# A change to a kernel

A Trainium2 kernel in raw Bass. Each change is traced through the code before it is run; then its result is given, and at the end why.

## The inputs

The reference program's inputs, by name, type and shape:

~~~text
x: float32 [4, 256, 512]
ctx_4096: float32 [4, 1601, 512]
mask_BxSxS2_ff0: float32 [4, 256, 1601]
L0_xattn_wq: float32 [512, 4096]
L0_xattn_wk: float32 [512, 1024]
L0_xattn_wv: float32 [512, 1024]
L0_xattn_wo: float32 [4096, 512]
L0_ffn_gate: float32 [8, 16]
L0_ffn_kernel: float32 [512, 512]
L0_ffn_bias: float32 [512]
L0_ffn_lora_A: float32 [16, 32, 512]
L0_ffn_lora_B: float32 [16, 512, 32]
L0_ffn_lora_A_shared: float32 [32, 512]
L0_ffn_lora_B_shared: float32 [512, 32]
~~~

## The kernel

This version passes the check below. Parts that the changes do not touch are left out, as marked.

~~~python
from contextlib import ExitStack
import concourse.bass as bass
import concourse.mybir as mybir
from concourse.alu_op_type import AluOpType as ALU
F32 = mybir.dt.float32
F32R = mybir.dt.float32r
ACT = mybir.ActivationFunctionType
AX = mybir.AxisListType
P = 128
BATCH, SQ, DM = 4, 256, 512
SK = 1601
HEADS, KVH, DH = 32, 8, 128
HPG = HEADS // KVH
DC = DM // P
QT = SQ // P
NT = BATCH * QT
HW = HPG * P
SKP = SK + 1
KTILES = -(-SK // P)
KREM = SK - (KTILES - 1) * P
KCH = [(0, 402, 402), (402, 400, 400), (802, 400, 400), (1202, 400, 399)]
NCH = len(KCH)
SCH = HPG * NCH
PARTS = [(0, 0), (0, 1), (1, 0)]
RING = 3
TV, TH = -(-KTILES // 4), KTILES + 1
TG = TV + 2 * TH
LORAS, RANK = 16, 32
EPS = 1e-5
# ... lines 30 to 34 left out
    PAIRS = KVH // 2
    with ExitStack() as ctx:
        sb = lambda name, shape, dt=F32: ctx.enter_context(nc.sbuf_tensor(name, shape, dt))
        ps = lambda name: ctx.enter_context(nc.psum_tensor(name, [P, 512], F32))
        ident = sb("q_ident", [P, P])
        xt = sb("q_x", [P, NT, DM])
        xn = sb("q_norm", [P, NT, DM])
        stats = sb("q_stats", [P, NT, 6])
        mean_var = sb("q_mean_var", [P, NT, 2])
        var_eps = sb("q_var_eps", [P, NT])
        minus_half = sb("q_minus_half", [P, NT])
        rstd = sb("q_rstd", [P, NT])
        cos_t = sb("q_cos", [P, 512])
        sin_t = sb("q_sin", [P, 512])
        xT_hl = sb("q_xT_hl", [P, 2, DC, NT * P], F32R)
        w_raw = sb("q_w_raw", [P, 2, DC, HW])
        w_hl = sb("q_w_hl", [P, 2, 2, DC, HW], F32R)
# ... lines 52 to 56 left out
        x_in, tab_in = sem("q_x_in"), sem("q_tab_in")
        w_in = [sem(f"q_w_in{i}") for i in range(2)]
        ident_set, ident_done, half_set = sem("q_ident_set"), sem("q_ident_done"), sem("q_half_set")
        stat_done, aggr_done, veps_done = sem("q_stat_done"), sem("q_aggr_done"), sem("q_veps_done")
        rstd_done, xn_done = sem("q_rstd_done"), sem("q_xn_done")
        t_filled, t_hi, t_lo = sem("q_t_filled"), sem("q_t_hi"), sem("q_t_lo")
        w_hi, w_lo = sem("q_w_hi"), sem("q_w_lo")
# ... lines 64 to 68 left out
        block = ctx.enter_context(nc.Block())
        @block.sync
        def _(sp):
            sp.dma_start(xt[:, :, :], x.rearrange("b (t p) d -> p (b t) d", p=P)).then_inc(x_in, 16)
            sp.dma_start(cos_t[:, :], cos_q).then_inc(tab_in, 16)
            sp.dma_start(sin_t[:, :], sin_q).then_inc(tab_in, 16)
            for s in range(2):
                sp.dma_start(w_raw[:, s, :, :], wq_v[:, :, s * HW:(s + 1) * HW]).then_inc(w_in[s], 16)
            def store(group, s):
                sp.wait_ge(q_lo, (group + 1) * CH + LO_CREDIT)
                sp.dma_start(q_scratch[bass.ds(group, 1), :, :, :].rearrange("o n p w -> p (o n) w").bitcast(F32),
                             q_out[:, s, :, :, :].rearrange("p n h w -> p n (h w)").bitcast(F32)).then_inc(q_stored[s], 16)
            with sp.Fori(0, PAIRS - 1) as pair:
                for s in range(2):
                    group = pair * 2 + s
                    sp.wait_ge(w_lo, group + 1)
                    sp.dma_start(w_raw[:, s, :, :], wq_v[:, :, bass.ds((group + 2) * HW, HW)]).then_inc(w_in[s], 16)
                    store(group, s)
            for s in range(2):
                store(KVH - 2 + s, s)
            for s in range(2):
                sp.wait_ge(q_stored[s], 16 * (PAIRS + 1))
# ... lines 91 to 123 left out
        def _(act):
            for s in range(2):
                act.sem_inc(q_stored[s], 16)
            def weights_hi(group, s, turn):
                act.wait_ge(w_in[s], 16 * (turn + 1))
                act.wait_ge(q_filled, (group - 1) * CH + FILLED_CREDIT)
                act.activation(w_hl[:, s, 0, :, :], w_raw[:, s, :, :], ACT.Copy).then_inc(w_hi, 1)
            def queries_hi(pair, s, last=False):
                group = pair * 2 + s
                act.wait_ge(q_stored[s], 16 * (pair + 1))
                for c in range(CH):
                    hh, tc = divmod(c, 2)
                    if c == CH // 2 and not last:
                        weights_hi(group + 1, 1 - s, pair + s)
                    act.wait_ge(q_sum, group * CH + c + 1)
                    act.activation(q_out[:, s, tc * 4:tc * 4 + 4, 0, hh * P:(hh + 1) * P],
                                   rot[:, c % 2, :].rearrange("p (n q) -> p n q", q=P), ACT.Copy).then_inc(q_hi, 1)
            weights_hi(0, 0, 0)
            for n in range(NT):
                act.wait_ge(t_filled, n + 1)
                act.activation(xT_hl[:, 0, :, n * P:(n + 1) * P],
                               t_bank[n % 2][:, :].rearrange("p (c q) -> p c q", q=P), ACT.Copy).then_inc(t_hi, 1)
            with act.Fori(0, PAIRS - 1) as pair:
                for s in range(2):
                    queries_hi(pair, s)
            queries_hi(PAIRS - 1, 0)
            queries_hi(PAIRS - 1, 1, last=True)
# ... lines 151 to 185 left out
        def _(pe):
            pe.sem_inc(q_filled, FILLED_CREDIT)
            pe.wait_ge(ident_done, 1)
            for n in range(NT):
                pe.wait_ge(xn_done, n + 1)
                if n >= 2:
                    pe.wait_ge(t_lo, n - 1)
                for c in range(DC):
                    last = pe.transpose(t_bank[n % 2][:, c * P:(c + 1) * P], xn[:, n, c * P:(c + 1) * P], ident[:, :])
                last.then_inc(t_filled, 1)
            pe.wait_ge(t_lo, NT)
            with pe.Fori(0, PAIRS) as pair:
                for s in range(2):
                    group = pair * 2 + s
                    pe.wait_ge(w_lo, group + 1)
                    for c in range(CH):
                        hh, tc = divmod(c, 2)
                        bank = q_bank[c % 4]
                        pe.wait_ge(q_mul, group * CH + c - 3 + MUL_CREDIT)
                        steps = [(a, b, k) for a, b in PARTS for k in range(DC)]
                        for a, b, k in steps:
                            last = pe.matmul(bank[:, :], w_hl[:, s, a, k, hh * P:(hh + 1) * P],
                                             xT_hl[:, b, k, tc * 512:(tc + 1) * 512],
                                             start=(a, b, k) == steps[0], stop=(a, b, k) == steps[-1])
                        last.then_inc(q_filled, 1)
def attention_stage(nc, sem, ctx_t, mask, wk, wv, cos_k, sin_k, q_scratch, o_scratch):
    with ExitStack() as ctx:
        sb = lambda name, shape, dt=F32: ctx.enter_context(nc.sbuf_tensor(name, shape, dt))
        ps = lambda name: ctx.enter_context(nc.psum_tensor(name, [P, 512], F32))
        ident = sb("a_ident", [P, P])
# ... lines 216 to 220 left out
        w_raw = sb("a_w_raw", [P, DC, DH])
# ... lines 222 to 244 left out
        ident_set, ident_done = sem("a_ident_set"), sem("a_ident_done")
# ... lines 246 to 250 left out
        w_in = sem("a_w_in")
        wk_hi, wk_lo, wv_hi, wv_lo = sem("a_wk_hi"), sem("a_wk_lo"), sem("a_wv_hi"), sem("a_wv_lo")
        p_filled, vT_done = sem("a_p_filled"), sem("a_vT_done")
        k_mul, k_sum, k_hi, k_lo = sem("a_k_mul"), sem("a_k_sum"), sem("a_k_hi"), sem("a_k_lo")
# ... lines 255 to 263 left out
        VOFF = [TV, 0]
# ... lines 265 to 269 left out
        EXP_PARTS = [(0, 802), (802, SK)]
# ... lines 271 to 291 left out
        block = ctx.enter_context(nc.Block())
        @block.sync
        def _(sp):
# ... lines 295 to 299 left out
            def load_w(w, g):
                sp.dma_start(w_raw[:, :, :], w.rearrange("(c p) n -> p c n", p=P)[:, :, bass.ds(g * DH, DH)]).then_inc(w_in, 16)
# ... lines 302 to 326 left out
            def head(b, g, hg, kind):
                T = t_base(hg)
# ... lines 329 to 361 left out
        def _(pool):
# ... lines 363 to 387 left out
            def head(b, g, hg, kind):
                T = t_base(hg)
# ... lines 390 to 401 left out
        def _(act):
# ... lines 403 to 411 left out
            def high(n, T, t, i):
                act.wait_ge(t_filled, T + i + 1)
                bank, j = t_bank[i % RING], i - VOFF[t]
                if j < -1:
                    act.activation(v_hl[:, 0, 4 * i:4 * i + 4, :], bank[:, :].rearrange("p (j d) -> p j d", d=DH),
                                   ACT.Copy).then_inc(t_hi, 1)
                elif j == -1:
                    act.activation(v_hl[0:KREM, 0, KTILES - 1, :], bank[0:KREM, 0:DH], ACT.Copy).then_inc(t_hi, 1)
                elif j < KTILES:
                    if j >= RING:
                        act.wait_ge(pv_done, n * KTILES + j - RING + 1)
                    rows = key_rows(j)
                    act.activation(pT_hl[0:rows, j % RING, 0, :], bank[0:rows, :], ACT.Copy).then_inc(t_hi, 1)
                else:
                    act.activation(inv_rows[:, :], bank[:, :], ACT.Copy).then_inc(t_hi, 1)
            def half(n, T, t, more, next_b, done=0):
# ... lines 428 to 460 left out
            def head(b, g, hg, kind):
                T = t_base(hg)
# ... lines 463 to 470 left out
        def _(dve):
            def read_scores(n, t, k):
                u, c = divmod(k, NCH)
                start, _, width = KCH[c]
# ... lines 475 to 482 left out
            def context(b, q):
                c, start, real = piece(q)
                dve.wait_ge(ctx_hi, b * PIECES + q + 1)
                dve.tensor_tensor(out=ctxT_hl[:, 1, c, start:start + real], in0=ctx_raw[:, q % 2, 0:real],
                                  in1=ctxT_hl[:, 0, c, start:start + real].bitcast(F32), op=ALU.subtract).then_inc(ctx_lo, 1)
            def low(T, t, i):
                dve.wait_ge(t_hi, T + i + 1)
                bank, j = t_bank[i % RING], i - VOFF[t]
                if j < -1:
                    high, dst = v_hl[:, 0, 4 * i:4 * i + 4, :], v_hl[:, 1, 4 * i:4 * i + 4, :]
                    src = bank[:, :].rearrange("p (j d) -> p j d", d=DH)
                elif j == -1:
                    high, dst = (v_hl[0:KREM, h, KTILES - 1, :] for h in range(2))
                    src = bank[0:KREM, 0:DH]
                else:
                    high, dst = (pT_hl[0:key_rows(j), j % RING, h, :] for h in range(2))
                    src = bank[0:key_rows(j), :]
                dve.tensor_tensor(out=dst, in0=src, in1=high.bitcast(F32), op=ALU.subtract).then_inc(t_lo, 1)
            def half(n, T, t, more, hg, b, next_b, done=0):
                for i in range(done, 2):
                    low(T, t, i)
                if more:
                    dve.wait_ge(mask_in[1 - t], 16 * ((next_b if t == 1 and next_b is not None else b) + 1))
                for i in range(STEPS[t]):
# ... lines 507 to 511 left out
                    if t == 0 and next_b is not None and i < PIECES:
                        context(next_b, i)
                    if i == SUM_AT:
                        dve.wait_ge(exp_done, (n + 1) * HPG * 2)
                        dve.tensor_tensor(out=row_sum[:, :], in0=part_sum[:, t, :, 0], in1=part_sum[:, t, :, 1],
                                          op=ALU.add).then_inc(sum_done, 1)
# ... lines 518 to 524 left out
            def keys(hg, T=None):
                for c, (start, width, _) in enumerate(KCH):
                    i = hg * NCH + c
                    if c == NCH - 1 and T is not None:
                        low(T, 1, 0)
                        low(T, 1, 1)
                    bank, r = p_bank[c % 2], c % 2
                    dve.wait_ge(p_filled, hg * 2 * NCH + c + 1)
                    if T is not None or c >= 2:
                        dve.wait_ge(k_lo, i - 1)
                    cols = slice(start, start + width)
                    dve.tensor_tensor(out=rot[0:64, r, 0:width], in0=bank[64:128, 0:width], in1=sin_t[64:128, cols], op=ALU.mult)
                    dve.tensor_tensor(out=rot[64:128, r, 0:width], in0=bank[0:64, 0:width], in1=sin_t[0:64, cols], op=ALU.mult)
                    dve.tensor_tensor(out=straight[:, r, 0:width], in0=bank[:, 0:width], in1=cos_t[:, cols], op=ALU.mult).then_inc(k_mul, 1)
                    dve.wait_ge(k_mul, i + 1)
                    dve.tensor_tensor(out=rot[:, r, 0:width], in0=rot[:, r, 0:width], in1=straight[:, r, 0:width],
                                      op=ALU.add).then_inc(k_sum, 1)
            def prologue():
                dve.sem_inc(s_read, READ_CREDIT)
                dve.sem_inc(t_lo, TURN_CREDIT)
# ... lines 545 to 551 left out
            def head(b, g, hg, kind):
                T = t_base(hg)
                next_b = b + 1 if kind == "next batch" else None
                half(hg * 2, T, 0, True, hg, b, next_b)
                if kind != "end":
                    keys(hg + 1, T + TV + TH)
                half(hg * 2 + 1, T + TV + TH, 1, kind != "end", hg, b, next_b, done=2 if kind != "end" else 0)
            over_heads(dve, prologue, head)
        @block.tensor
        def _(pe):
            def project(w_hl, bank, start, width):
                steps = [(a, b, k) for a, b in PARTS for k in range(DC)]
                for a, b, k in steps:
                    last = pe.matmul(bank[:, 0:width], w_hl[:, a, k, :], ctxT_hl[:, b, k, start:start + width],
                                     start=(a, b, k) == steps[0], stop=(a, b, k) == steps[-1])
                last.then_inc(p_filled, 1)
            def keys(hg, b, T=None):
                pe.wait_ge(wk_lo, hg + 1)
                pe.wait_ge(ctx_lo, (b + 1) * PIECES)
                for c, (start, width, _) in enumerate(KCH):
                    if c == NCH - 1 and T is not None:
# ... lines 573 to 577 left out
            def values(hg):
                pe.wait_ge(wv_lo, hg + 1)
                for c, (start, width, _) in enumerate(KCH):
# ... lines 581 to 585 left out
            def scores(n, t, k):
                u, c = divmod(k, NCH)
                start, width, _ = KCH[c]
                pe.wait_ge(s_read, n * SCH + k - 1 + READ_CREDIT)
                for i, (a, b) in enumerate(PARTS):
                    last = pe.matmul(s_bank[k % 2][:, 0:width], qT_hl[:, t, a, u * P:(u + 1) * P],
                                     kT_hl[:, b, start:start + width], start=i == 0, stop=i == 2)
                last.then_inc(s_filled, 1)
            def fill(n, T, t, i, hg):
                pe.wait_ge(t_lo, T + max(0, i - RING + 1))
                bank, j = t_bank[i % RING], i - VOFF[t]
                if j < 0:
                    tiles = range(4 * i, min(4 * i + 4, KTILES))
                    pe.wait_ge(vT_done, hg * NCH + sum(start < (tiles[-1] + 1) * P for start, _, _ in KCH))
                    for v in tiles:
                        rows = key_rows(v)
                        last = pe.transpose(bank[0:rows, (v % 4) * P:(v % 4 + 1) * P], vT[:, v * P:v * P + rows], ident[:, :])
                elif j < KTILES:
                    if j == 0:
                        pe.wait_ge(exp_done, (n + 1) * HPG * 2)
                    rows = key_rows(j)
                    for u in range(HPG):
                        last = pe.transpose(bank[0:rows, u * P:(u + 1) * P], probs[:, t, u, j * P:j * P + rows], ident[:, :])
                else:
                    pe.wait_ge(wide_done, n + 1)
                    for u in range(HPG):
                        last = pe.transpose(bank[:, u * P:(u + 1) * P], inv_wide[:, u, :], ident[:, :])
                last.then_inc(t_filled, 1)
            def half(n, T, t, more, hg, done=0):
                for i in range(done, 2):
                    fill(n, T, t, i, hg)
                for i in range(STEPS[t]):
                    if i + 2 <= STEPS[t]:
                        fill(n, T, t, i + 2, hg)
                    if more:
                        for k in chunks_at[t][i]:
                            if k == 0:
                                pe.wait_ge(q_in[1 - t], 16 * (hg + 1 + t))
                            if t == 1 and k < NCH:
                                pe.wait_ge(k_lo, (hg + 1) * NCH + k + 1)
                            scores(n + 1, 1 - t, k)
                    j = i - VOFF[t]
                    if j >= 0:
                        rows = key_rows(j)
                        pe.wait_ge(t_lo, T + i + 1)
                        for p, (a, b) in enumerate(PARTS):
                            last = pe.matmul(o_bank[:, :], v_hl[0:rows, a, j, :], pT_hl[0:rows, j % RING, b, :],
                                             start=j == 0 and p == 0, stop=j == KTILES - 1 and p == 2)
                        last.then_inc(pv_done, 1)
            def prologue():
                pe.sem_inc(t_filled, TURN_CREDIT)
                pe.wait_ge(ident_done, 1)
                pe.wait_ge(pad_set, 1)
                keys(0, 0)
                pe.wait_ge(q_in[0], 16)
                pe.wait_ge(k_lo, NCH)
                for k in range(SCH):
                    scores(0, 0, k)
            def head(b, g, hg, kind):
                T = t_base(hg)
                values(hg)
                half(hg * 2, T, 0, True, hg)
                if kind != "end":
# ... lines 649 to 656 stand in the diff
        w_hl = sb("p_w_hl", [P, 2, 2, HPG, DM], F32R)
# ... lines 658 to 795 stand in the diff
        def _(pool):
            pool.memset(ident[:, :], 0.0).then_inc(ident_set, 1)
            pool.memset(minus_half[:, :], -0.5).then_inc(half_set, 1)
# ... lines 799 to 846 stand in the diff
                dve.tensor_copy(diag[rows, :], ident[rows, rows]).then_inc(diag_done, 1)
            dve.wait_ge(diag_done, APK)
            dve.wait_ge(gates_in, 16 * APK)
# ... lines 850 to 931 stand in the diff
        sem = lambda name: ctx.enter_context(nc.semaphore(name))
        q_scratch = nc.dram_tensor("q_scratch", (KVH, NT, P, 2 * HW), F32R, kind="Internal").ap()
# ... lines 934 to 942 stand in the diff
    angle = np.arange(SKP, dtype=f)[None, :] * inv_freq[:, None]
    cos, sin = np.cos(angle.astype(np.float64)), np.sin(angle.astype(np.float64))
    cos, sin = np.concatenate([cos, cos]), np.concatenate([sin, -sin])
    scale = 1.0 / np.sqrt(float(DH))
    q = lambda a: np.tile(a[:, :SQ] * scale, (1, 512 // SQ)).astype(f)
    return q(cos), q(sin), cos.astype(f), sin.astype(f)
_INS = ["x", "ctx_4096", "mask_BxSxS2_ff0", "L0_xattn_wq", "L0_xattn_wk", "L0_xattn_wv", "L0_xattn_wo",
        "L0_ffn_gate", "L0_ffn_kernel", "L0_ffn_bias", "L0_ffn_lora_A", "L0_ffn_lora_B",
        "L0_ffn_lora_A_shared", "L0_ffn_lora_B_shared"]
_TABLES = ["cos_q", "sin_q", "cos_k", "sin_k"]
def kernel(**inputs):
    import numpy as np
    import concourse.bacc as bacc
    from concourse.bass_utils import run_bass_kernel_spmd
    nc = bacc.Bacc("TRN2", target_bir_lowering=False, num_devices=1)
# ... lines 958 to 960 left out
    for name, a in named:
        arrays[f"in_{name}"] = a
        args.append(nc.dram_tensor(f"in_{name}", a.shape, mybir.dt.from_np(a.dtype), kind="ExternalInput").ap())
    args.append(nc.dram_tensor("out", (BATCH, SQ, DM), F32, kind="ExternalOutput").ap())
    program(nc, *args)
    r = run_bass_kernel_spmd(nc, [arrays], core_ids=[0])
    return r.results[0]["out"]
~~~

## The check

Each version is built for the chip and then run in the instruction-level simulator with its race detector on. The run must end, and the outputs must be finite and agree with the reference within bounds. A version can fail by a data race, a semaphore race, a deadlock, NaN or inf, wrong values, a read of memory that it has not written, or a refusal by the build. The simulator fills memory that was never written with NaN and refuses most reads of bytes that still belong to an earlier tile.

## Change 1, to the kernel above

~~~diff
--- before.py
+++ after.py
@@ -649,8 +649,12 @@
                     keys(hg + 1, b + 1 if kind == "next batch" else b, T + TV + TH)
                 half(hg * 2 + 1, T + TV + TH, 1, kind != "end", hg, done=2 if kind != "end" else 0)
             over_heads(pe, prologue, head)
-def projection_stage(nc, sem, x, wo, o_scratch, x2):
-    PAIRS = KVH // 2
+def output_stage(nc, sem, x, wo, kern, bias, gate_t, lora_a, lora_b_t, a_shared_t, b_shared_t, o_scratch, out):
+    NK = LORAS * RANK // P
+    APK = P // RANK
+    ORDER = [4, 5, 6, 7, 0, 1, 2, 3]
+    HALF = NT // 2
+    LAST = KVH - 1
     with ExitStack() as ctx:
         sb = lambda name, shape, dt=F32: ctx.enter_context(nc.sbuf_tensor(name, shape, dt))
         w_raw = sb("p_w_raw", [P, 2, HPG, DM])
@@ -658,138 +662,88 @@
         o_raw = sb("p_o_raw", [P, 2, NT, HW])
         o_hl = sb("p_o_hl", [P, 2, 2, NT, HW], F32R)
         xt = sb("p_x", [P, NT, DM])
+        ident = sb("p_ident", [P, P])
+        diag = sb("p_diag", [P, RANK])
+        bias_rows = sb("p_bias", [P, DM])
+        gates = sb("p_gates", [P, NK, NT])
+        G = sb("p_G", [P, NK, NT, RANK])
+        asT_raw = sb("p_asT_raw", [P, DC, RANK])
+        bsT_raw = sb("p_bsT_raw", [RANK, DM])
+        asT_hl = sb("p_asT_hl", [P, 2, DC, RANK], F32R)
+        bsT_hl = sb("p_bsT_hl", [RANK, 2, DM], F32R)
+        aT_hl = sb("p_aT_hl", [P, 2, DC, NT * RANK], F32R)
+        bT_hl = sb("p_bT_hl", [P, 2, 2, DM], F32R)
+        stats = sb("p_stats", [P, NT, 6])
+        mean_var = sb("p_mean_var", [P, NT, 2])
+        var_eps = sb("p_var_eps", [P, NT])
+        minus_half = sb("p_minus_half", [P, 1])
+        rstd = sb("p_rstd", [P, NT])
+        a_raw = o_raw[:, 1, 0:HALF, :]
+        bT_raw = o_raw[:, 1, HALF:NT, :]
+        xn = o_raw[:, 0, :, :]
+        y = o_raw[:, 1, :, :]
+        xT_hl = o_hl[:, 0, :, :, :]
+        k_hl = w_hl[:, 0, :, :, :]
+        ax_hl = w_hl[:, 1, :, 0:2, :]
+        axs_hl = w_hl[0:RANK, 1, :, 2:4, :]
         acc = [ctx.enter_context(nc.psum_tensor(f"p_acc{n}", [P, DM], F32)) for n in range(NT)]
-        x_in = sem("p_x_in")
+        x_in, bias_in, gates_in, lora_in = sem("p_x_in"), sem("p_bias_in"), sem("p_gates_in"), sem("p_lora_in")
         w_in = [sem(f"p_w_in{s}") for s in range(2)]
         o_in = [sem(f"p_o_in{s}") for s in range(2)]
+        shared_in = sem("p_shared_in")
+        ident_set, ident_done, half_set, zeroed = sem("p_ident_set"), sem("p_ident_done"), sem("p_half_set"), sem("p_zeroed")
+        diag_done, G_done = sem("p_diag_done"), sem("p_G_done")
+        shared_hi, shared_lo = sem("p_shared_hi"), sem("p_shared_lo")
+        lora_filled, lora_hi, lora_lo = sem("p_lora_filled"), sem("p_lora_hi"), sem("p_lora_lo")
         w_hi, w_lo, o_hi, o_lo = sem("p_w_hi"), sem("p_w_lo"), sem("p_o_hi"), sem("p_o_lo")
-        group_done = sem("p_group_done")
-        x2_done = sem("p_x2_done")
-        GROUP_CREDIT = 2
-        wo_v = wo.rearrange("(g h p) n -> g p h n", p=P, h=HPG)
+        tile_done = sem("p_tile_done")
+        x2_done, stat_done, aggr_done, veps_done = sem("p_x2_done"), sem("p_stat_done"), sem("p_aggr_done"), sem("p_veps_done")
+        rstd_done, xn_done, xb_done = sem("p_rstd_done"), sem("p_xn_done"), sem("p_xb_done")
+        xT_filled, xT_hi, xT_lo = sem("p_xT_filled"), sem("p_xT_hi"), sem("p_xT_lo")
+        ax_filled, ax_hi, ax_lo = sem("p_ax_filled"), sem("p_ax_hi"), sem("p_ax_lo")
+        y_filled, y_done, stored = sem("p_y_filled"), sem("p_y_done"), sem("p_stored")
+        def lora_fills():
+            for i in range(2):
+                yield acc[i][:, :].rearrange("p (c m) -> p c m", c=2), [aT_hl[:, h, 2 * i:2 * i + 2, :] for h in range(2)]
+            for i in range(2):
+                yield acc[2 + i][:, :], [bT_hl[:, h, i, :] for h in range(2)]
+        def ax_fills(half):
+            for q in range(APK):
+                rows, cols = slice(q * RANK, (q + 1) * RANK), slice(q * P, (q + 1) * P)
+                yield acc[0][rows, cols], [ax_hl[rows, h, half, cols] for h in range(2)]
+            yield acc[1][0:RANK, :], [axs_hl[:, h, half, :] for h in range(2)]
+        AX_PARTS = APK + 1
+        Y_BANK = [2, 3, 4, 5, 6, 7, 0, 1]
         block = ctx.enter_context(nc.Block())
         @block.sync
         def _(sp):
-            def load(group, s):
-                sp.dma_start(w_raw[:, s, :, :], wo_v[bass.ds(group, 1), :, :, :].rearrange("o p h n -> (o p) h n")).then_inc(w_in[s], 16)
+            def load_w(src, s):
+                sp.dma_start(w_raw[:, s, :, :], src).then_inc(w_in[s], 16)
+            def load_group(group, s):
+                load_w(wo.rearrange("(g h p) n -> g p h n", p=P, h=HPG)[bass.ds(group, 1), :, :, :].rearrange("o p h n -> (o p) h n"), s)
                 sp.dma_start(o_raw[:, s, :, :], o_scratch[bass.ds(group, 1), :, :, :].rearrange("o n p w -> p (o n) w")).then_inc(o_in[s], 16)
-            for s in range(2):
-                load(s, s)
-            sp.dma_start(xt[:, :, :], x.rearrange("b (t p) d -> p (b t) d", p=P)).then_inc(x_in, 16)
-            with sp.Fori(0, PAIRS - 1) as pair:
-                for s in range(2):
-                    group = pair * 2 + s
-                    sp.wait_ge(w_lo, group + 1)
-                    sp.wait_ge(o_lo, group + 1)
-                    load(group + 2, s)
-        @block.scalar
-        def _(act):
-            with act.Fori(0, PAIRS) as pair:
-                for s in range(2):
-                    group = pair * 2 + s
-                    act.wait_ge(group_done, group - 1 + GROUP_CREDIT)
-                    act.wait_ge(w_in[s], 16 * (pair + 1))
-                    act.activation(w_hl[:, s, 0, :, :], w_raw[:, s, :, :], ACT.Copy).then_inc(w_hi, 1)
-                    act.wait_ge(o_in[s], 16 * (pair + 1))
-                    act.activation(o_hl[:, s, 0, :, :], o_raw[:, s, :, :], ACT.Copy).then_inc(o_hi, 1)
-        @block.gpsimd
-        def _(pool):
-            with pool.Fori(0, PAIRS) as pair:
-                for s in range(2):
-                    pool.wait_ge(w_hi, pair * 2 + s + 1)
-                    pool.tensor_tensor(out=w_hl[:, s, 1, :, :], in0=w_raw[:, s, :, :],
-                                       in1=w_hl[:, s, 0, :, :].bitcast(F32), op=ALU.subtract).then_inc(w_lo, 1)
-        @block.vector
-        def _(dve):
-            with dve.Fori(0, PAIRS) as pair:
-                for s in range(2):
-                    dve.wait_ge(o_hi, pair * 2 + s + 1)
-                    dve.tensor_tensor(out=o_hl[:, s, 1, :, :], in0=o_raw[:, s, :, :],
-                                      in1=o_hl[:, s, 0, :, :].bitcast(F32), op=ALU.subtract).then_inc(o_lo, 1)
-            dve.wait_ge(x_in, 16)
-            dve.wait_ge(group_done, KVH + GROUP_CREDIT)
-            for n in range(NT):
-                dve.tensor_tensor(out=x2[:, n, :], in0=acc[n][:, :], in1=xt[:, n, :], op=ALU.add).then_inc(x2_done, 1)
-            dve.wait_ge(x2_done, NT)
-        @block.tensor
-        def _(pe):
-            pe.sem_inc(group_done, GROUP_CREDIT)
-            def group(pair, s, first=False, final=False):
-                pe.wait_ge(w_lo, pair * 2 + s + 1)
-                pe.wait_ge(o_lo, pair * 2 + s + 1)
-                for hh in range(HPG):
-                    for n in range(NT):
-                        for i, (a, b) in enumerate(PARTS):
-                            last = pe.matmul(acc[n][:, :], o_hl[:, s, a, n, hh * P:(hh + 1) * P], w_hl[:, s, b, hh, :],
-                                             start=first and hh == 0 and i == 0, stop=final and hh == HPG - 1 and i == 2)
-                last.then_inc(group_done, 1)
-            group(0, 0, first=True)
-            group(0, 1)
-            with pe.Fori(1, PAIRS - 1) as pair:
-                for s in range(2):
-                    group(pair, s)
-            group(PAIRS - 1, 0)
-            group(PAIRS - 1, 1, final=True)
-def dense_stage(nc, sem, kern, bias, gate_t, lora_a, lora_b_t, a_shared_t, b_shared_t, x2, out):
-    NK = LORAS * RANK // P
-    APK = P // RANK
-    with ExitStack() as ctx:
-        sb = lambda name, shape, dt=F32: ctx.enter_context(nc.sbuf_tensor(name, shape, dt))
-        ident = sb("d_ident", [P, P])
-        diag = sb("d_diag", [P, RANK])
-        k_raw = sb("d_k_raw", [P, DC, DM])
-        k_hl = sb("d_k_hl", [P, 2, DC, DM], F32R)
-        bias_rows = sb("d_bias", [P, DM])
-        x2_bias = sb("d_x2_bias", [P, NT, DM])
-        a_raw = sb("d_a_raw", [P, NK, DM])
-        asT_raw = sb("d_asT_raw", [P, DC, RANK])
-        bsT_raw = sb("d_bsT_raw", [RANK, DM])
-        gates = sb("d_gates", [P, NK, NT])
-        G = sb("d_G", [P, NK, NT, RANK])
-        bT = sb("d_bT", [P, NK, DM])
-        asT_hl = sb("d_asT_hl", [P, 2, DC, RANK], F32R)
-        bs_hl = sb("d_bs_hl", [RANK, 2, DM], F32R)
-        aT_hl = sb("d_aT_hl", [P, 2, DC, NT * RANK], F32R)
-        b_hl = sb("d_b_hl", [P, 2, 2, DM], F32R)
-        stats = sb("d_stats", [P, NT, 6])
-        mean_var = sb("d_mean_var", [P, NT, 2])
-        var_eps = sb("d_var_eps", [P, NT])
-        minus_half = sb("d_minus_half", [P, NT])
-        rstd = sb("d_rstd", [P, NT])
-        xn = sb("d_norm", [P, NT, DM])
-        xT_hl = sb("d_xT_hl", [P, 2, DC, NT * P], F32R)
-        ax_hl = sb("d_ax_hl", [P, 2, NT, P], F32R)
-        axs_hl = sb("d_axs_hl", [RANK, 2, NT * P], F32R)
-        y = sb("d_y", [P, NT, DM])
-        bank = [ctx.enter_context(nc.psum_tensor(f"d_b{i}", [P, DM], F32)) for i in range(4)]
-        y_bank = [ctx.enter_context(nc.psum_tensor(f"d_y{i}", [P, DM], F32)) for i in range(4)]
-        lora_in, gates_in = sem("d_lora_in"), sem("d_gates_in")
-        k_in, bias_in = sem("d_k_in"), sem("d_bias_in")
-        ident_set, ident_done, half_set, zeroed = sem("d_ident_set"), sem("d_ident_done"), sem("d_half_set"), sem("d_zeroed")
-        diag_done, G_done = sem("d_diag_done"), sem("d_G_done")
-        k_hi, k_lo, xb_done = sem("d_k_hi"), sem("d_k_lo"), sem("d_xb_done")
-        stat_done, aggr_done, veps_done = sem("d_stat_done"), sem("d_aggr_done"), sem("d_veps_done")
-        rstd_done, xn_done = sem("d_rstd_done"), sem("d_xn_done")
-        shared_hi, shared_lo = sem("d_shared_hi"), sem("d_shared_lo")
-        filled, hi, lo = sem("d_filled"), sem("d_hi"), sem("d_lo")
-        y_filled, y_done, stored = sem("d_y_filled"), sem("d_y_done"), sem("d_stored")
-        F_AT, F_B, F_XT, F_AX, F_AXS = 0, 2, 4, 12, 14
-        block = ctx.enter_context(nc.Block())
-        @block.sync
-        def _(sp):
             for n in range(APK):
                 sp.dma_start(gates[n * RANK:(n + 1) * RANK, :, :],
                              gate_t.rearrange("(k n) b -> n k b", n=APK)[n:n + 1, :, :].to_broadcast([RANK, NK, NT])
                              ).then_inc(gates_in, 16)
-            sp.dma_start(bT[:, :, :], lora_b_t.rearrange("n r o -> (n r) o").rearrange("(k p) o -> p k o", p=P)).then_inc(lora_in, 16)
-            sp.dma_start(a_raw[:, :, :], lora_a.rearrange("n r i -> (n r) i").rearrange("(k p) i -> p k i", p=P)).then_inc(lora_in, 16)
-            sp.dma_start(asT_raw[:, :, :], a_shared_t.rearrange("(c p) r -> p c r", p=P)).then_inc(lora_in, 16)
-            sp.dma_start(bsT_raw[:, :], b_shared_t).then_inc(lora_in, 16)
-            sp.dma_start(k_raw[:, :, :], kern.rearrange("(c p) n -> p c n", p=P)).then_inc(k_in, 16)
+            sp.dma_start(a_raw, lora_a.rearrange("n r i -> (n r) i").rearrange("(k p) i -> p k i", p=P)).then_inc(lora_in, 16)
+            sp.dma_start(bT_raw, lora_b_t.rearrange("n r o -> (n r) o").rearrange("(k p) o -> p k o", p=P)).then_inc(lora_in, 16)
+            load_group(0, 0)
+            sp.dma_start(asT_raw[:, :, :], a_shared_t.rearrange("(c p) r -> p c r", p=P)).then_inc(shared_in, 16)
+            sp.dma_start(bsT_raw[:, :], b_shared_t).then_inc(shared_in, 16)
+            sp.wait_ge(lora_filled, 4)
+            load_group(1, 1)
+            sp.dma_start(xt[:, :, :], x.rearrange("b (t p) d -> p (b t) d", p=P)).then_inc(x_in, 16)
             sp.dma_start(bias_rows[:, :], bias.rearrange("(o n) -> o n", o=1).to_broadcast([P, DM])).then_inc(bias_in, 16)
+            with sp.Fori(0, KVH // 2 - 1) as pair:
+                for s in range(2):
+                    sp.wait_ge(o_lo, pair * 4 + s * 2 + 2)
+                    load_group(pair * 2 + s + 2, s)
+            sp.wait_ge(w_lo, LAST)
+            load_w(kern.rearrange("(c p) n -> p c n", p=P), 0)
             out_v = out.rearrange("b (t p) d -> (b t) p d", p=P)
-            for n in range(NT):
-                sp.wait_ge(y_done, n + 1)
+            for i, n in enumerate(ORDER):
+                sp.wait_ge(y_done, i + 1)
                 sp.dma_start(out_v[n, :, :], y[:, n, :]).then_inc(stored, 16)
             sp.wait_ge(stored, 16 * NT)
         @block.gpsimd
@@ -799,48 +753,70 @@
             pool.wait_ge(ident_set, 1)
             pool.affine_select(out=ident[:, :], in_=ident[:, :], compare_op=ALU.not_equal, fill=1.0,
                                base=0, pattern=[[-1, P]], channel_multiplier=1).then_inc(ident_done, 1)
-            pool.memset(ax_hl[:, :, :, :].bitcast(F32), 0.0).then_inc(zeroed, 1)
             pool.wait_ge(half_set, 1)
-            pool.wait_ge(veps_done, 1)
-            pool.tensor_tensor(out=rstd[:, :], in0=var_eps[:, :], in1=minus_half[:, :], op=ALU.pow).then_inc(rstd_done, 1)
-            pool.wait_ge(k_hi, 1)
-            pool.tensor_tensor(out=k_hl[:, 1, :, :], in0=k_raw[:, :, :], in1=k_hl[:, 0, :, :].bitcast(F32), op=ALU.subtract).then_inc(k_lo, 1)
             pool.wait_ge(bias_in, 16)
-            for n in range(NT):
-                pool.tensor_tensor(out=x2_bias[:, n, :], in0=x2[:, n, :], in1=bias_rows[:, :], op=ALU.add).then_inc(xb_done, 1)
-        def drains():
-            for i in range(2):
-                yield F_AT + i, bank[(F_AT + i) % 4][:, :].rearrange("p (c m) -> p c m", c=2), [aT_hl[:, h, 2 * i:2 * i + 2, :] for h in range(2)]
-            for i in range(2):
-                yield F_B + i, bank[(F_B + i) % 4][:, :], [b_hl[:, h, i, :] for h in range(2)]
-            for n in range(NT):
-                yield F_XT + n, bank[(F_XT + n) % 4][:, :].rearrange("p (c q) -> p c q", q=P), [xT_hl[:, h, :, n * P:(n + 1) * P] for h in range(2)]
-            for i in range(2):
-                for q in range(APK):
-                    rows = slice(q * RANK, (q + 1) * RANK)
-                    yield F_AX + i, bank[(F_AX + i) % 4][rows, q * P:(q + 1) * P], [ax_hl[rows, h, 4 * i + q, :] for h in range(2)]
-            for i in range(2):
-                yield F_AXS + i, bank[(F_AXS + i) % 4][0:RANK, :], [axs_hl[:, h, 512 * i:512 * (i + 1)] for h in range(2)]
+            def add_bias(i):
+                pool.wait_ge(xn_done, i + 1)
+                n = ORDER[i]
+                pool.tensor_tensor(out=xt[:, n, :], in0=xt[:, n, :], in1=bias_rows[:, :], op=ALU.add).then_inc(xb_done, 1)
+            for i, n in enumerate(ORDER):
+                pool.wait_ge(veps_done, i + 1)
+                pool.tensor_tensor(out=rstd[:, n:n + 1], in0=var_eps[:, n:n + 1], in1=minus_half[:, :], op=ALU.pow).then_inc(rstd_done, 1)
+                if i >= 2:
+                    add_bias(i - 2)
+            pool.wait_ge(tile_done, KVH * NT)
+            pool.memset(ax_hl.bitcast(F32), 0.0).then_inc(zeroed, 1)
+            add_bias(NT - 2)
+            add_bias(NT - 1)
         @block.scalar
         def _(act):
-            act.wait_ge(k_in, 16)
-            act.activation(k_hl[:, 0, :, :], k_raw[:, :, :], ACT.Copy).then_inc(k_hi, 1)
-            act.wait_ge(lora_in, 16 * 4)
-            act.activation(asT_hl[:, 0, :, :], asT_raw[:, :, :], ACT.Copy).then_inc(shared_hi, 1)
-            act.activation(bs_hl[:, 0, :], bsT_raw[:, :], ACT.Copy).then_inc(shared_hi, 1)
-            act.wait_ge(zeroed, 1)
-            for f, src, (high, _) in drains():
-                act.wait_ge(filled, f + 1)
-                act.activation(high, src, ACT.Copy).then_inc(hi, 1)
+            def high(src, dst, done):
+                act.activation(dst, src, ACT.Copy).then_inc(done, 1)
+            def weights(group, s, turn, free=None):
+                if free is not None:
+                    act.wait_ge(tile_done, free)
+                act.wait_ge(w_in[s], 16 * (turn + 1))
+                high(w_raw[:, s, :, :], w_hl[:, s, 0, :, :], w_hi)
+            def heads(s, turn):
+                act.wait_ge(o_in[s], 16 * (turn + 1))
+                for tiles in (slice(HALF, NT), slice(0, HALF)):
+                    high(o_raw[:, s, tiles, :], o_hl[:, s, 0, tiles, :], o_hi)
+            weights(0, 0, 0)
+            heads(0, 0)
+            for i, (src, (dst, _)) in enumerate(lora_fills()):
+                act.wait_ge(lora_filled, i + 1)
+                high(src, dst, lora_hi)
+            act.wait_ge(shared_in, 16 * 2)
+            high(asT_raw[:, :, :], asT_hl[:, 0, :, :], shared_hi)
+            high(bsT_raw[:, :], bsT_hl[:, 0, :], shared_hi)
+            weights(1, 1, 0)
+            heads(1, 0)
+            with act.Fori(1, KVH // 2) as pair:
+                for s in range(2):
+                    weights(pair * 2 + s, s, pair, (pair * 2 + s - 1) * NT)
+                    heads(s, pair)
+            weights(KVH, 0, KVH // 2, LAST * NT)
+            for i, n in enumerate(ORDER):
+                act.wait_ge(xT_filled, i + 1)
+                high(acc[n][:, :], xT_hl[:, 0, n, :], xT_hi)
+                if i == HALF + 1:
+                    act.wait_ge(zeroed, 1)
+                    for p, (src, (dst, _)) in enumerate(ax_fills(1)):
+                        act.wait_ge(ax_filled, 1 + p // APK)
+                        high(src, dst, ax_hi)
+            for p, (src, (dst, _)) in enumerate(ax_fills(0)):
+                act.wait_ge(ax_filled, 3 + p // APK)
+                high(src, dst, ax_hi)
         @block.vector
         def _(dve):
-            for n in range(NT):
-                dve.bn_stats(stats[:, n, :], x2[:, n, :]).then_inc(stat_done, 1)
-            for n in range(NT):
-                dve.wait_ge(stat_done, n + 1)
-                dve.bn_aggr(mean_var[:, n, :], stats[:, n, :]).then_inc(aggr_done, 1)
-            dve.wait_ge(aggr_done, NT)
-            dve.tensor_scalar(var_eps[:, :], mean_var[:, :, 1], EPS, None, ALU.add).then_inc(veps_done, 1)
+            def low(raw, parts, done):
+                dve.tensor_tensor(out=parts[1], in0=raw, in1=parts[0].bitcast(F32), op=ALU.subtract).then_inc(done, 1)
+            def group(g, s):
+                dve.wait_ge(w_hi, g + 1)
+                low(w_raw[:, s, :, :], [w_hl[:, s, h, :, :] for h in range(2)], w_lo)
+                for i, tiles in enumerate((slice(HALF, NT), slice(0, HALF))):
+                    dve.wait_ge(o_hi, 2 * g + i + 1)
+                    low(o_raw[:, s, tiles, :], [o_hl[:, s, h, tiles, :] for h in range(2)], o_lo)
             dve.wait_ge(ident_done, 1)
             for n in range(APK):
                 rows = slice(n * RANK, (n + 1) * RANK)
@@ -850,82 +826,146 @@
             dve.tensor_tensor(out=G[:, :, :, :].rearrange("p k b r -> p (k b) r"),
                               in0=gates[:, :, :].rearrange("p k b -> p (k b)").unsqueeze(2).to_broadcast([P, NK * NT, RANK]),
                               in1=diag[:, :].unsqueeze(1).to_broadcast([P, NK * NT, RANK]), op=ALU.mult).then_inc(G_done, 1)
+            group(0, 0)
+            for i, (src, parts) in enumerate(lora_fills()):
+                dve.wait_ge(lora_hi, i + 1)
+                low(src, parts, lora_lo)
             dve.wait_ge(shared_hi, 2)
-            dve.tensor_tensor(out=asT_hl[:, 1, :, :], in0=asT_raw[:, :, :], in1=asT_hl[:, 0, :, :].bitcast(F32), op=ALU.subtract).then_inc(shared_lo, 1)
-            dve.tensor_tensor(out=bs_hl[:, 1, :], in0=bsT_raw[:, :], in1=bs_hl[:, 0, :].bitcast(F32), op=ALU.subtract).then_inc(shared_lo, 1)
-            dve.wait_ge(rstd_done, 1)
-            for n in range(NT):
-                dve.tensor_scalar(xn[:, n, :], x2[:, n, :], mean_var[:, n, 0:1], rstd[:, n:n + 1],
+            low(asT_raw[:, :, :], [asT_hl[:, h, :, :] for h in range(2)], shared_lo)
+            low(bsT_raw[:, :], [bsT_hl[:, h, :] for h in range(2)], shared_lo)
+            group(1, 1)
+            with dve.Fori(1, KVH // 2) as pair:
+                for s in range(2):
+                    group(pair * 2 + s, s)
+            def norm_start(i):
+                n = ORDER[i]
+                dve.wait_ge(tile_done, LAST * NT + i + 1)
+                dve.tensor_tensor(out=xt[:, n, :], in0=acc[n][:, :], in1=xt[:, n, :], op=ALU.add).then_inc(x2_done, 1)
+                dve.wait_ge(x2_done, i + 1)
+                dve.bn_stats(stats[:, n, :], xt[:, n, :]).then_inc(stat_done, 1)
+                dve.wait_ge(stat_done, i + 1)
+                dve.bn_aggr(mean_var[:, n, :], stats[:, n, :]).then_inc(aggr_done, 1)
+                dve.wait_ge(aggr_done, i + 1)
+                dve.tensor_scalar(var_eps[:, n:n + 1], mean_var[:, n, 1:2], EPS, None, ALU.add).then_inc(veps_done, 1)
+            def norm_end(i):
+                n = ORDER[i]
+                dve.wait_ge(rstd_done, i + 1)
+                dve.tensor_scalar(xn[:, n, :], xt[:, n, :], mean_var[:, n, 0:1], rstd[:, n:n + 1],
                                   ALU.subtract, ALU.mult).then_inc(xn_done, 1)
-            for i, (f, src, (high, low)) in enumerate(drains()):
-                dve.wait_ge(hi, i + 1)
-                ins = dve.tensor_tensor(out=low, in0=src, in1=high.bitcast(F32), op=ALU.subtract)
-                if f not in (F_AX, F_AX + 1) or (i - F_AX) % APK == APK - 1:
-                    ins.then_inc(lo, 1)
-            for n in range(NT):
-                dve.wait_ge(y_filled, n + 1)
-                dve.wait_ge(xb_done, n + 1)
-                dve.tensor_tensor(out=y[:, n, :], in0=y_bank[n % 4][:, :], in1=x2_bias[:, n, :], op=ALU.add).then_inc(y_done, 1)
+            def turned_low(i):
+                n = ORDER[i]
+                dve.wait_ge(xT_hi, i + 1)
+                low(acc[n][:, :], [xT_hl[:, h, n, :] for h in range(2)], xT_lo)
+            def ax_low(half, first):
+                for p, (src, parts) in enumerate(ax_fills(half)):
+                    dve.wait_ge(ax_hi, first + p + 1)
+                    low(src, parts, ax_lo)
+            dve.wait_ge(x_in, 16)
+            for i in range(NT + 3):
+                if i < NT:
+                    norm_start(i)
+                if 1 <= i < NT + 1:
+                    norm_end(i - 1)
+                if i == NT:
+                    dve.wait_ge(w_hi, KVH + 1)
+                    low(w_raw[:, 0, :, :], [k_hl[:, h, :, :] for h in range(2)], w_lo)
+                if i >= 3:
+                    turned_low(i - 3)
+                    if i - 3 == HALF + 1:
+                        ax_low(1, 0)
+            ax_low(0, AX_PARTS)
+            for i, n in enumerate(ORDER):
+                dve.wait_ge(y_filled, i + 1)
+                dve.wait_ge(xb_done, i + 1)
+                dve.tensor_tensor(out=y[:, n, :], in0=acc[Y_BANK[i]][:, :], in1=xt[:, n, :], op=ALU.add).then_inc(y_done, 1)
         @block.tensor
         def _(pe):
-            def free(f):
-                if f >= 4:
-                    pe.wait_ge(lo, f - 3)
             def three(dst, stationary, moving, start=True, stop=True):
                 for i, (a, b) in enumerate(PARTS):
                     last = pe.matmul(dst, stationary(a), moving(b), start=start and i == 0, stop=stop and i == 2)
                 return last
-            pe.wait_ge(ident_done, 1)
-            pe.wait_ge(lora_in, 16 * 4)
+            def tile(g, s, i, first=False, final=False):
+                n = ORDER[i]
+                if i == 0:
+                    pe.wait_ge(w_lo, g + 1)
+                if i % HALF == 0:
+                    pe.wait_ge(o_lo, 2 * g + 1 + i // HALF)
+                if first and i == HALF:
+                    pe.wait_ge(lora_lo, 4)
+                for hh in range(HPG):
+                    last = three(acc[n][:, :], lambda h: o_hl[:, s, h, n, hh * P:(hh + 1) * P],
+                                 lambda h: w_hl[:, s, h, hh, :], start=first and hh == 0, stop=final and hh == HPG - 1)
+                last.then_inc(tile_done, 1)
+            def turn(i):
+                n = ORDER[i]
+                pe.wait_ge(xn_done, i + 1)
+                for c in range(DC):
+                    last = pe.transpose(acc[n][:, c * P:(c + 1) * P], xn[:, n, c * P:(c + 1) * P], ident[:, :])
+                last.then_inc(xT_filled, 1)
+            def ax(half, turned, drained):
+                pe.wait_ge(xT_lo, turned)
+                if drained:
+                    pe.wait_ge(ax_lo, drained)
+                tiles = slice(half * HALF, (half + 1) * HALF)
+                for c in range(DC):
+                    last = three(acc[0][:, :], lambda h: aT_hl[:, h, c, half * P:(half + 1) * P],
+                                 lambda h: xT_hl[:, h, tiles, c * P:(c + 1) * P], start=c == 0, stop=c == DC - 1)
+                last.then_inc(ax_filled, 1)
+                for c in range(DC):
+                    last = three(acc[1][0:RANK, :], lambda h: asT_hl[:, h, c, :],
+                                 lambda h: xT_hl[:, h, tiles, c * P:(c + 1) * P], start=c == 0, stop=c == DC - 1)
+                last.then_inc(ax_filled, 1)
+            def results(i):
+                n, bank = ORDER[i], acc[Y_BANK[i]]
+                if i == 0:
+                    pe.wait_ge(w_lo, KVH + 1)
+                pe.wait_ge(xT_lo, NT)
+                if Y_BANK[i] < 2:
+                    pe.wait_ge(ax_lo, 2 * AX_PARTS)
+                for c in range(DC):
+                    three(bank[:, :], lambda h: xT_hl[:, h, n, c * P:(c + 1) * P], lambda h: k_hl[:, h, c, :],
+                          start=c == 0, stop=False)
+                half, cols = n // HALF, slice(n % HALF * P, (n % HALF + 1) * P)
+                pe.wait_ge(ax_lo, AX_PARTS * (i // HALF + 1))
+                three(bank[:, :], lambda h: ax_hl[:, h, half, cols], lambda h: bT_hl[:, h, half, :], start=False, stop=False)
+                last = three(bank[:, :], lambda h: axs_hl[:, h, half, cols], lambda h: bsT_hl[:, h, :], start=False)
+                last.then_inc(y_filled, 1)
+            pe.wait_ge(lora_in, 16 * 2)
             pe.wait_ge(G_done, 1)
             for i in range(2):
-                free(F_AT + i)
                 for cc in range(2):
                     c = 2 * i + cc
                     for k in range(NK):
-                        last = pe.matmul(bank[(F_AT + i) % 4][:, cc * 256:(cc + 1) * 256], a_raw[:, k, c * P:(c + 1) * P],
+                        last = pe.matmul(acc[i][:, cc * 256:(cc + 1) * 256], a_raw[:, k, c * P:(c + 1) * P],
                                          G[:, k, :, :].rearrange("p b r -> p (b r)"), start=k == 0, stop=k == NK - 1)
-                last.then_inc(filled, 1)
+                last.then_inc(lora_filled, 1)
             for i in range(2):
-                free(F_B + i)
                 for k in range(NK):
-                    last = pe.matmul(bank[(F_B + i) % 4][:, :], G[:, k, i * APK:(i + 1) * APK, :].rearrange("p b r -> p (b r)"),
-                                     bT[:, k, :], start=k == 0, stop=k == NK - 1)
-                last.then_inc(filled, 1)
-            for n in range(NT):
-                pe.wait_ge(xn_done, n + 1)
-                free(F_XT + n)
-                for c in range(DC):
-                    last = pe.transpose(bank[(F_XT + n) % 4][:, c * P:(c + 1) * P], xn[:, n, c * P:(c + 1) * P], ident[:, :])
-                last.then_inc(filled, 1)
-            for i in range(2):
-                pe.wait_ge(lo, F_XT + 4 * i + 4)
-                free(F_AX + i)
-                for c in range(DC):
-                    last = three(bank[(F_AX + i) % 4][:, :], lambda h: aT_hl[:, h, c, i * P:(i + 1) * P],
-                                 lambda h: xT_hl[:, h, c, 512 * i:512 * (i + 1)], start=c == 0, stop=c == DC - 1)
-                last.then_inc(filled, 1)
-            for i in range(2):
-                free(F_AXS + i)
-                for c in range(DC):
-                    last = three(bank[(F_AXS + i) % 4][0:RANK, :], lambda h: asT_hl[:, h, c, :],
-                                 lambda h: xT_hl[:, h, c, 512 * i:512 * (i + 1)], start=c == 0, stop=c == DC - 1)
-                last.then_inc(filled, 1)
-            pe.wait_ge(k_lo, 1)
+                    last = pe.matmul(acc[2 + i][:, :], G[:, k, i * APK:(i + 1) * APK, :].rearrange("p b r -> p (b r)"),
+                                     bT_raw[:, k, :], start=k == 0, stop=k == NK - 1)
+                last.then_inc(lora_filled, 1)
+            for s in range(2):
+                for i in range(NT):
+                    tile(s, s, i, first=s == 0)
+            with pe.Fori(1, KVH // 2 - 1) as pair:
+                for s in range(2):
+                    for i in range(NT):
+                        tile(pair * 2 + s, s, i)
+            for i in range(NT):
+                tile(LAST - 1, 0, i)
+            for i in range(NT):
+                tile(LAST, 1, i, final=True)
+                if i >= 2:
+                    turn(i - 2)
             pe.wait_ge(shared_lo, 2)
-            for n in range(NT):
-                if n >= 4:
-                    pe.wait_ge(y_done, n - 3)
-                if n == 0:
-                    pe.wait_ge(lo, F_AXS + 1)
-                if n == 4:
-                    pe.wait_ge(lo, F_AXS + 2)
-                tile = slice(n * P, (n + 1) * P)
-                for c in range(DC):
-                    three(y_bank[n % 4][:, :], lambda h: xT_hl[:, h, c, tile], lambda h: k_hl[:, h, c, :], start=c == 0, stop=False)
-                three(y_bank[n % 4][:, :], lambda h: ax_hl[:, h, n, :], lambda h: b_hl[:, h, n // 4, :], start=False, stop=False)
-                last = three(y_bank[n % 4][:, :], lambda h: axs_hl[:, h, tile], lambda h: bs_hl[:, h, :], start=False)
-                last.then_inc(y_filled, 1)
+            ax(1, HALF + 2, 0)
+            turn(NT - 2)
+            turn(NT - 1)
+            for i in range(HALF - 2):
+                results(i)
+            ax(0, NT, AX_PARTS)
+            for i in range(HALF - 2, NT):
+                results(i)
 def program(nc, x, ctx_t, mask, wq, wk, wv, wo, gate_t, kern, bias, lora_a, lora_b_t, a_shared_t, b_shared_t,
             cos_q, sin_q, cos_k, sin_k, out):
     with ExitStack() as ctx:
@@ -934,9 +974,7 @@
         o_scratch = nc.dram_tensor("o_scratch", (KVH, NT, P, HW), F32, kind="Internal").ap()
         query_stage(nc, sem, x, wq, cos_q, sin_q, q_scratch)
         attention_stage(nc, sem, ctx_t, mask, wk, wv, cos_k, sin_k, q_scratch, o_scratch)
-        x2 = ctx.enter_context(nc.sbuf_tensor("x2", [P, NT, DM], F32))
-        projection_stage(nc, sem, x, wo, o_scratch, x2)
-        dense_stage(nc, sem, kern, bias, gate_t, lora_a, lora_b_t, a_shared_t, b_shared_t, x2, out)
+        output_stage(nc, sem, x, wo, kern, bias, gate_t, lora_a, lora_b_t, a_shared_t, b_shared_t, o_scratch, out)
 def rotary_tables(np):
     f = np.float32
     inv_freq = f(1.0) / np.power(f(10000.0), np.arange(0, DH, 2, dtype=f) / f(DH))
~~~

### Trace

1. Hunks in order.
 - 649–658: `projection_stage` becomes `output_stage`; constants `ORDER`, `HALF`=4, `LAST`=7.
 - 658–795: `dense_stage` merged in. `o_raw`, `o_hl` and `w_hl` gain aliases: `a_raw`, `bT_raw`, `xn`, `y`, `xT_hl`, `k_hl`, `ax_hl`, `axs_hl`. All eight PSUM banks are `acc`; semaphores renamed; SP queue rewritten.
 - Pool hunk: rstd per tile, bias added into `xt`, memset of `ax_hl`.
 - ACT, DVE and PE hunks: rewritten around `tile_done`, `xT_*`, `ax_*`, `y_*`.
 - `program`: `x2` is gone, one call replaces two.

2. Space and shapes. w_raw 16, w_hl 32, o_raw 32, o_hl 64 and xt 16 KiB make 160. The rest (G 4, aT_hl 8, bT_hl 8, bsT_hl 4, bias 2, bsT_raw 2 and small ones) is about 31. About 191 KiB is well under the 208 usable. Eight `acc` of 2 KiB fill PSUM exactly. Semaphores here are 41, where the two old stages had 38. `a_raw` is `[P,4,512]` with NK=4 and HW=DM=512, so the load fits.

3. Opening. SP puts LoRA A and B into `o_raw[:,1]`, then group 0 into slot 0. Does `load_group(1, 1)` overwrite operands still being read? `sp.wait_ge(lora_filled, 4)` comes first, and the fourth increment is on the last LoRA matmul; the Trainium skill says in its TensorE text that matmuls complete in program order. PE waits `lora_in` 32 (two DMAs) and `G_done`. The removed `ident_done` wait on PE is carried by `G_done`: DVE waits `ident_done` before diag and G.

4. LoRA drains against the first tiles. LoRA writes acc 0..3. `tile(0,0,0..3)` uses n=4..7, other banks. At i=4 `pe.wait_ge(lora_lo, 4)` holds acc[0..3] until DVE has read them. DVE runs `group(0, 0)` first, needing w_hi 1 and o_hi 1, 2, which ACT gives before its drains. No cycle.

5. Group loop. SP trip pair=0, s=0 waits o_lo≥2, pair=2, s=1 waits o_lo≥12, then loads groups 2..7. The old `w_lo` wait is gone from that loop: can w_raw be reloaded while DVE reads it? In `group`, the w subtraction precedes both o ones on DVE, whose queue is strict FIFO, so o_lo covers it; `keys` in the attention stage likewise lets the increment on `straight` cover two earlier DVE writes. ACT's reads are covered by w_hi and o_hi, which DVE awaited.
 For ACT, g=2 waits tile_done≥8 (group 0 done), g=7 waits 48 (groups 0..5 done). Both w_hl[:,s] and o_hl[:,s] were last read by g-2. PE runs 0,1, then Fori pairs 1,2 (groups 2..5), then 6 and 7: eight. `2 * g` with a loop value has a precedent in `16 * (pair + 1)`.

6. Kern. SP waits w_lo≥7, so group 6 has left w_raw[:,0]. Loads on w_in[0] are groups 0,2,4,6 and kern, 80; `weights(KVH, 0, KVH // 2, LAST * NT)` waits 80 and tile_done 56, after which w_hl[:,0] has no reader. DVE's low waits w_hi 9 and PE's `results(0)` waits w_lo 9.

7. Norm aliases. `xn` overlays o_raw[:,0]. Group 6 is its last user; DVE waits tile_done≥57, and PE reached group 7 only after o_lo≥15. `xT_hl` overlays o_hl[:,0]: group 6 matmuls finish before tile 57. In `norm_start`, x2, stats, aggr and veps each have a wait between. Pool computes the matching rstd column. `add_bias(i)` overwrites xt[:,n] only after xn_done i+1, when its last statistics and normalisation reads are over.

8. Deadlock in the tail? PE after tile i (i≥2) does `turn(i-2)`, needing xn_done i-1. DVE iteration i-1 gives it after norm_start(i-1), needing tile_done 56+i, already issued. At DVE iteration 3, turned_low(0) needs xT_hi 1, from ACT after turn(0); ACT's prior wait on kern does not depend on that. At i=7 PE issues turn(5), then ax(1) waits xT_lo 6. DVE gives it at iteration 8 after norm_end(7) and the kern low, whose w_hi 9 ACT set before its drains. ACT has set xT_hi 6 before it blocks on `zeroed`; Pool needs only xn_done 6 and tile_done 64. Then ax(1) fills, ACT emits five ax_hi, DVE drains to ax_lo 5, and turn(6), turn(7), turned_low(6), (7) follow, giving xT_lo 8. DVE then awaits ax_hi 6; PE reaches ax(0) after results 0 and 1, which need w_lo 9, xT_lo 8 and ax_lo 5, all reached. No cycle.

9. PSUM reuse. turn(i) writes acc[n] after xn_done, hence after DVE's residual read. ax(1) writes acc[0] and acc[1], turned as i=4 and 5: xT_lo 6 covers both. ax(0) writes them again with ax_lo≥5. results use banks 2,3,4,5,6,7,0,1: xT_lo 8 clears all turns, and the two `Y_BANK[i] < 2` cases wait ax_lo 10. May ACT and DVE meet on acc[0]? DVE part p waits ax_hi p+1 while ACT takes quadrant p+1; the skill's PSUM text has different quadrants of one bank running clean. Every new accumulation begins with `start=True`; transposes do not leave bits that matter. In the LoRA A fills the second half's start clears only bits, and the first half has finished accumulating.

10. ax_hl over w_hl[:,1]. The memset waits `pool.wait_ge(tile_done, KVH * NT)` = 64, the end of group 7. ACT's blocks wait `zeroed`; axs_hl is written wholly on partitions 0..31 before its 32-row matmul. Half 1 is read by results 0..3 (n=4..7, ax_lo 5), half 0 by 4..7 (ax_lo 10). Could results read half 0 early? n=4..7 index half 1 only, so ACT's later writes are disjoint.

11. Values. ax columns are tiles half*4+q in natural order, matching `ax_hl[rows, h, half, cols]` and `n % HALF`. xT_hl holds chunk c at c*P for each tile, as `results` reads it. Output y[:,n] overlays o_raw[:,1], unused after group 7's split; SP stores by ORDER with y_done i+1. The eight stores share one semaphore, awaited only in total, 128.

12. Weighing: no fault is found. The riskiest access is the zeroing and refilling of w_hl[:,1] as ax_hl, closed by `pool.wait_ge(tile_done, KVH * NT)`, with the dropped w_lo wait next, closed by DVE order. The forecast is a pass; the leftover risk is some ordering missed in the long tail.

Verdict before the run: it passes the check (chance of passing: 88 in 100).

### Result

The version passed the check.

## Why change 1 passed

A near version failed with a semaphore race:

~~~text
SemaphoreRace: PE (I-7389) waits for semaphore $165 p_lora_in >= 32, which can be met by SP (I-6962) (incremented it to 16), SP (I-6963) (incremented it to 32) and also by SP (I-6966) (incremented it to 48), SP (I-6967) (incremented it to 64): on hardware the wait may pass after either.
~~~

From that version to this one:

~~~diff
--- before.py
+++ after.py
@@ -691,4 +691,5 @@
         w_in = [sem(f"p_w_in{s}") for s in range(2)]
         o_in = [sem(f"p_o_in{s}") for s in range(2)]
+        shared_in = sem("p_shared_in")
         ident_set, ident_done, half_set, zeroed = sem("p_ident_set"), sem("p_ident_done"), sem("p_half_set"), sem("p_zeroed")
         diag_done, G_done = sem("p_diag_done"), sem("p_G_done")
@@ -729,6 +730,6 @@
             sp.dma_start(bT_raw, lora_b_t.rearrange("n r o -> (n r) o").rearrange("(k p) o -> p k o", p=P)).then_inc(lora_in, 16)
             load_group(0, 0)
-            sp.dma_start(asT_raw[:, :, :], a_shared_t.rearrange("(c p) r -> p c r", p=P)).then_inc(lora_in, 16)
-            sp.dma_start(bsT_raw[:, :], b_shared_t).then_inc(lora_in, 16)
+            sp.dma_start(asT_raw[:, :, :], a_shared_t.rearrange("(c p) r -> p c r", p=P)).then_inc(shared_in, 16)
+            sp.dma_start(bsT_raw[:, :], b_shared_t).then_inc(shared_in, 16)
             sp.wait_ge(lora_filled, 4)
             load_group(1, 1)
@@ -737,6 +738,5 @@
             with sp.Fori(0, KVH // 2 - 1) as pair:
                 for s in range(2):
-                    sp.wait_ge(w_lo, pair * 2 + s + 1)
-                    sp.wait_ge(o_lo, (pair * 2 + s + 1) * 2)
+                    sp.wait_ge(o_lo, pair * 4 + s * 2 + 2)
                     load_group(pair * 2 + s + 2, s)
             sp.wait_ge(w_lo, LAST)
@@ -787,5 +787,5 @@
                 act.wait_ge(lora_filled, i + 1)
                 high(src, dst, lora_hi)
-            act.wait_ge(lora_in, 16 * 4)
+            act.wait_ge(shared_in, 16 * 2)
             high(asT_raw[:, :, :], asT_hl[:, 0, :, :], shared_hi)
             high(bsT_raw[:, :], bsT_hl[:, 0, :], shared_hi)
~~~

The easiest place to break was PE's opening wait, `pe.wait_ge(lora_in, 16 * 2)`. It must mean that both `a_raw` and `bT_raw` have landed.

SP issues those two DMAs, then `load_group(0, 0)`, then the shared LoRA loads of `asT_raw` and `bsT_raw`. No wait stands between them; SP's first wait, `sp.wait_ge(lora_filled, 4)`, comes after all of them. In the near version the shared loads also incremented `lora_in`. The message says that the wait for 32 can be met by I-6962 and I-6963 (likely `a_raw` and `bT_raw`) and also by I-6966 and I-6967 (likely the shared loads).

Here the shared loads increment `shared_in`. So `lora_in` gets 2 × 16 = 32 in all, and PE waits for that whole total. ACT waits `act.wait_ge(shared_in, 16 * 2)`, again the whole total.

The rule, in the message and in the Trainium skill's DMA text, is that DMAs in flight on one semaphore finish independently, so an intermediate value does not tell which data has landed. On a chip the near version could let PE read unlanded LoRA bytes (not run).

The trace in hindsight. The forecast was right. Step 3 decided it, with "PE waits `lora_in` 32 (two DMAs)". It did not ask about the shared loads that follow on SP, and `shared_in` is not traced in any step.

Step 2 is false: "the two old stages had 38". The removed stages had 11 and 26 semaphores, 37 in all; the 41 is right.

Step 8 is false: "Pool needs only xn_done 6 and tile_done 64". Before the memset Pool also passes `bias_in` 16 and `veps_done` up to 8. `norm_start(7)` gives the latter once tile_done is 64, so the finding of no cycle stands.

The pass settles, for the simulator, the tail's wait order and the `ax_hl` overlay on `w_hl[:,1]`. No step rested on left-out lines.

To carry over. When stages are merged and loads move to the front of a queue, list every DMA that increments each semaphore and check that a wait for part of the total cannot be met by later DMAs already in flight.
